# A change to a kernel

A Trainium2 kernel in raw Bass. Each change is traced through the code before it is run; then its result is given, and at the end why.

## The inputs

The reference program's inputs, by name, type and shape:

~~~text
L0_attn_x: float32 [32, 256, 128]
L0_attn_wq: float32 [128, 1024]
L0_attn_wk_down: float32 [128, 64]
L0_attn_wv_down: float32 [128, 64]
L0_attn_wk_up: float32 [32, 128]
L0_attn_wv_up: float32 [32, 128]
L0_attn_wo: float32 [1024, 128]
L0_ffn_switch_w: float32 [128, 8]
L0_ffn_switch_b: float32 [8]
L0_ffn_w1: float32 [8, 128, 512]
L0_ffn_b1: float32 [8, 512]
L0_ffn_w2: float32 [8, 512, 128]
L0_ffn_b2: float32 [8, 128]
L1_attn_w_qkv: float32 [384, 128]
L1_attn_w_out: float32 [128, 128]
L1_attn_b_out: float32 [128]
L1_ffn_w_gate: int32 [384, 128]
L1_ffn_w_up: int32 [384, 128]
L1_ffn_w_down: int32 [128, 384]
L2_attn_ln_gamma: float32 [128]
L2_attn_ln_beta: float32 [128]
L2_attn_W_in: float32 [128, 512]
L2_attn_b_in: float32 [512]
L2_attn_conv_w: float32 [256, 3]
L2_attn_conv_b: float32 [256]
L2_attn_W_delta: float32 [256, 256]
L2_attn_b_delta: float32 [256]
L2_attn_W_out: float32 [256, 128]
L2_attn_b_out: float32 [128]
L2_ffn_W1: float32 [8, 512, 128]
L2_ffn_b1: float32 [8, 512]
L2_ffn_W2: float32 [8, 128, 512]
L2_ffn_b2: float32 [8, 128]
L3_attn_w_in: float32 [256, 128]
L3_attn_b_in: float32 [256]
L3_attn_w_a: float32 [128, 1, 32]
L3_attn_b_a: float32 [128]
L3_attn_w_b: float32 [128, 1, 32]
L3_attn_b_b: float32 [128]
L3_attn_w_out: float32 [128, 256]
L3_attn_b_out: float32 [128]
L3_ffn_wqkv: float32 [2, 128, 1536]
L3_ffn_q_scale: float32 [2, 64]
L3_ffn_k_scale: float32 [2, 64]
L3_ffn_wo: float32 [2, 512, 128]
L3_ffn_ln_g: float32 [2, 128]
L3_ffn_ln_b: float32 [2, 128]
L3_ffn_w1: float32 [2, 128, 682]
L3_ffn_b1: float32 [2, 682]
L3_ffn_w2: float32 [2, 341, 128]
L3_ffn_b2: float32 [2, 128]
~~~

## The kernel

This version passes the check below. Parts that the changes do not touch are left out, as marked.

~~~python
import itertools
from contextlib import ExitStack
from dataclasses import dataclass
import numpy as np
import concourse.bass as bass
from concourse import mybir
F32 = mybir.dt.float32
I32 = mybir.dt.int32
U32 = mybir.dt.uint32
BF16 = mybir.dt.bfloat16
ALU = mybir.AluOpType
ACT = mybir.ActivationFunctionType
AX = mybir.AxisListType
P = 128
B, T = 32, 256
N = B * T
C = 512
ROUNDS = N // (2 * C)
# ... lines 19 to 21 left out
PRIME = 64
HEADS, N_KV, LAT = 8, 2, 32
EXPERTS, FF0 = 8, 512
FT0 = FF0 // P
TOK = N // P
# ... lines 27 to 32 left out
BLK = 32
class Step:
    def __init__(self, sem, by):
        self.sem, self.by, self.base, self.per = sem, by, by * PRIME, 0
        self.inc = (sem, by)
    def at(self, i, n=0):
        first = self.base + (n + 1) * self.by
        return (self.sem, i * (self.per * self.by) + first)
# ... lines 41 to 46 left out
            STEPS[name].base += (name in self.early) * per * STEPS[name].by
    def __exit__(self, *_):
        for name, per in self.per.items():
            STEPS[name].base += self.rounds * per * STEPS[name].by
            STEPS[name].per = 0
STEPS = {}
NUMBER = []
COMPUTE = [
    "mean", "centered", "squared", "variance", "deviation", "logged", "scaled", "normed", "copied",
    "projected", "freed_act", "freed_dve", "scores", "masked", "rowmax", "exps", "turned", "turned_sb",
    "mixed", "rowsum", "widened", "attended", "table", "sumsq", "rnorm", "straight", "crossed", "rotated", "unit",
    "up", "act_a", "act_b", "gated", "down", "silu", "weighed", "added", "prep", "prep_sb",
    "m1", "m2", "m3", "m4", "v1", "v2", "v3", "v4", "v5", "v6", "v7", "v8", "v9", "a1", "a2", "a3",
    "a4", "g1", "g2", "g3", "g4", "g5", "t_add", "first",
    "spread", "spread_sb", "q_ps", "q_sb", "k_ps", "k_sb", "v_ps", "v_sb", "o_ps", "o_sb",
    "v_mixed", "rawmax", "qt_ps", "qt_sb", "kt_ps", "kt_sb", "ot_ps", "ot_sb",
    "value_ps", "high_ps", "padded", "tapped", "convolved", "value", "gate_ps", "gate", "delta_ps", "tanh", "delta", "b_scan", "swept", "both", "fused", "gelu",
    "kv_ps", "k_exp", "k_relu", "q_exp", "q_relu", "k_phi", "q_phi", "heads_ps", "k_sum", "k_heads", "kv_heads", "num_ps",
    "den_ps", "den", "z_inv",
# ... lines 66 to 69 left out
def cols(i, u, width, parts=2):
    return bass.ds(i * (parts * width) + u * width, width)
def build(nc, a, out):
    ctx = ExitStack()
    with ctx:
# ... lines 75 to 78 left out
        for n in COMPUTE:
            STEPS[n] = Step(ctx.enter_context(nc.semaphore(n)), 1)
        for n in MOVES:
            STEPS[n] = Step(ctx.enter_context(nc.semaphore(n)), 16)
        for n in X_MOVES:
            STEPS[n] = Step(ctx.enter_context(nc.semaphore(n)), 16)
            STEPS[n].base = 0
        for n in POOL_MOVES:
            STEPS[n] = Step(ctx.enter_context(nc.semaphore(n)), 16)
            STEPS[n].base = 0
        m = {
# ... lines 90 to 92 left out
            "ident": keep("ident", [P, P]),
# ... lines 94 to 99 left out
        ps = ctx.enter_context(nc.psum_tensor("banks", [P, 8, C], F32))
# ... lines 101 to 123 left out
def on_chip(nc, mem):
    NUMBER.append(len(NUMBER))
    return lambda name, *shape, dt=F32: mem.enter_context(nc.sbuf_tensor(f"{name}_{NUMBER[-1]}", list(shape), dt))
def carve(area, *shapes):
    views, at = [], 0
# ... lines 129 to 136 left out
    S = STEPS
# ... lines 138 to 140 left out
def bank(ps, n, *shape):
    size = int(np.prod(shape))
    v = ps[:, n, 0:size]
    if len(shape) == 1:
        return v
    names = "abc"[:len(shape)]
    return v.rearrange(f"p ({' '.join(names)}) -> p {' '.join(names)}", **dict(zip(names[1:], shape[1:])))
def start(nc, m, a):
    S = STEPS
    with nc.Block() as block:
# ... lines 151 to 158 left out
        def _(pool):
            pool.memset(m["ident"][:], 0.0).then_inc(S["g1"].sem, 1)
# ... lines 161 to 169 left out
            for qb in range(2):
                pool.affine_select(out=m["causal"][:, qb, :], in_=m["causal"][:, qb, :], compare_op=ALU.is_ge,
                                   fill=NEG, base=qb * P, pattern=[[-1, T]], channel_multiplier=1)
                last = pool.affine_select(out=m["band"][:, qb, :], in_=m["band"][:, qb, :], compare_op=ALU.is_ge,
# ... lines 174 to 182 left out
def layer_norm(nc, ps, m, src, dst, ahead=(), clear=()):
    S, W = STEPS, 4
    R = N // (W * C)
    with ExitStack() as mem:
        buf = on_chip(nc, mem)
# ... lines 188 to 241 left out
def norm_pair(nc, ps, m, src, dst, dst2, gb):
    S, R, W = STEPS, 2 * ROUNDS, 4
    with ExitStack() as mem:
        buf = on_chip(nc, mem)
        rows, rows2 = buf("ln_rows", P, 3, W, P), buf("ln_rows2", P, 3, W, P)
        st, mv = buf("ln_stats", P, 2, 2, W, 6), buf("ln_moments", P, 2, R, W, 2)
        rs, shift = buf("ln_scale", P, 2, R, W), buf("ln_shift", P, R, W)
# ... lines 249 to 252 left out
        with Stage(1, mean=R, squared=R, variance=R, logged=R, deviation=R, centered=R, scaled=R, copied=R, normed=R // 2,
# ... lines 254 to 281 left out
            def _(dve):
                for n in range(R + 4):
                    if n < R:
                        dve.wait_ge(*S["mean"].at(0, n))
                        for t in range(W):
                            last = dve.bn_stats(st[:, 0, n % 2, t], ps[:, n % 3, t * P:(t + 1) * P])
                        last.then_inc(*S["squared"].inc)
                        dve.wait_ge(*S["squared"].at(0, n))
                        for t in range(W):
                            last = dve.bn_aggr(mv[:, 0, n, t], st[:, 0, n % 2, t])
# ... lines 292 to 297 left out
                    if 0 <= n - 2 < R:
                        c = n - 2
                        dve.wait_ge(*S["scaled"].at(0, c))
                        for t in range(W):
                            last = dve.bn_stats(st[:, 1, c % 2, t], rows[:, c % 3, t])
                        last.then_inc(*S["m3"].inc)
                        dve.wait_ge(*S["m3"].at(0, c))
                        for t in range(W):
                            last = dve.bn_aggr(mv[:, 1, c, t], st[:, 1, c % 2, t])
# ... lines 307 to 312 left out
            def _(act):
                act.preload_act_table_set("natural_log_exp_and_others")
                for n in range(R + 6):
# ... lines 316 to 320 left out
                    if 0 <= n - 1 < R:
# ... lines 322 to 326 left out
                        for t in range(W):
                            last = act.activation(rows[:, c % 3, t], ps[:, c % 3, t * P:(t + 1) * P], ACT.Identity,
# ... lines 329 to 346 left out
            def _(pool):
                for c in range(R):
# ... lines 349 to 351 left out
                    for t in range(W):
                        last = pool.tensor_scalar(rows2[:, c % 3, t], rows[:, c % 3, t], mv[:, 1, c, t, 0:1],
# ... lines 354 to 358 left out
def shift_in(pool, dst, src, i, u, width, free, parts=2, first=None):
    S = STEPS
    seqs = width // T
    pool.wait_ge(*free)
    pool.wait_ge(S["first"].sem, PRIME)
    for b in range(seqs):
        at = (i * (parts * width) + u * width if first is None else first) + b * T
        pool.tensor_copy(dst[0:64, b, :], src[0:64, bass.ds(at, T)])
        last = pool.tensor_copy(dst[64:128, b, 1:T], src[64:128, bass.ds(at, T - 1)])
# ... lines 368 to 372 left out
def written_out(rounds, lead, tail, body):
    for i in range(-lead, rounds + tail):
        body(i)
def there(i, n, per, rounds):
    return not isinstance(i, int) or 0 <= i * per + n < rounds * per
def first_layer(nc, ps, m, a):
    with ExitStack() as mem:
        buf = on_chip(nc, mem)
# ... lines 381 to 386 left out
        with ExitStack() as early:
            up_w, bias2 = on_chip(nc, early)("w1b1", P, EXPERTS, FF0 + FT0), on_chip(nc, early)("b2", P, EXPERTS, P)
            late = m["s"][:, N // 2:].rearrange("p (e f) -> p e f", e=EXPERTS)
            with ExitStack() as rows_mem:
                rows = on_chip(nc, rows_mem)("token_rows", P, TOK, P)
# ... lines 392 to 409 left out
def first_norm(nc, ps, m, a, r, w, rows, sorted_x):
    S, R = STEPS, ROUNDS * 2
    with ExitStack() as mem:
        buf = on_chip(nc, mem)
        xc, sq, sd = buf("ln_xc", P, 4, C), buf("ln_sq", P, 4, C), buf("ln_sd", P, 2, C)
        both, sb, zeros = buf("ident_switch", P, P + EXPERTS), buf("switch_b", P, EXPERTS), buf("zero_rows", P, 8, P)
# ... lines 416 to 426 left out
        with Stage(R, mean=1, centered=1, squared=1, variance=1, logged=1, deviation=1, normed=1, turned=1, turned_sb=1,
# ... lines 428 to 430 left out
                pool.tensor_copy(both[:, 0:P], m["ident"][:])
# ... lines 432 to 444 left out
            def _(pe):
                pe.wait_ge(S["g5"].sem, S["g5"].base + 1)
                for c in range(R + 4):
# ... lines 448 to 459 left out
                    if c >= 4:
                        pe.wait_ge(*S["normed"].at(c, -4))
                        pe.wait_ge(*S["v1"].at(c, -6))
                        for k in range(4):
                            b, at = tile_bank(c, k)
                            first = (c - 4) * C + k * P
                            mm = pe.matmul(ps[:, b, at:at + P + EXPERTS], m["xn"][:, first:first + P], both[:],
                                           start=True, stop=True)
                        mm.then_inc(*S["turned"].inc)
            @block.scalar
            def _(act):
                act.preload_act_table_set("natural_log_exp_and_others")
                for c in range(R + 2):
# ... lines 473 to 476 left out
                    if c >= 2:
# ... lines 478 to 482 left out
                        act.activation(sd[:, c % 2], sd[:, c % 2], ACT.Exp, scale=-0.5).then_inc(*S["deviation"].inc)
            @block.vector
            def _(dve):
                for c in range(R + 5):
# ... lines 487 to 491 left out
                    if 5 <= c:
# ... lines 493 to 495 left out
                        dve.wait_ge(*S["turned"].at(n, 0))
                        if n == 0:
                            dve.wait_ge(*early_in)
                        dve.tensor_copy(rows[:, 4 * n:4 * n + 4].rearrange("p (b k) d -> p b k d", b=2), got[:, :, :, 0:P])\
                            .then_inc(*S["turned_sb"].inc)
                        dve.tensor_tensor(r["lg"][:, 4 * n:4 * n + 4].rearrange("p (b k) e -> p b k e", b=2), got[:, :, :, P:],
                                          sb[:].unsqueeze(1).unsqueeze(1).to_broadcast([P, 2, 2, EXPERTS]), ALU.add)\
# ... lines 503 to 509 left out
        with Stage(1, prep=1, prep_sb=1), nc.Block() as block:
# ... lines 511 to 519 left out
            def _(dve):
                low, high, causal = slice(0, 64), slice(64, P), m["causal"]
                dve.tensor_scalar(w["hide"][low, 0], causal[low, 0, 0:P], -1e30, None, ALU.max)
                dve.tensor_scalar(w["hide"][low, 1], causal[low, 1, 64:64 + P], -1e30, None, ALU.max)
                dve.tensor_scalar(w["hide"][high, 0], causal[high, 0, 64:64 + P], -1e30, None, ALU.max)
                dve.tensor_scalar(w["hide"][high, 1], causal[high, 0, 0:P], -1e30, None, ALU.max)
                dve.tensor_copy(w["one"][:], m["ident"][:])
                for c in range(2):
                    dve.tensor_copy(w["wk"][:, c], wkd[:, c * LAT:(c + 1) * LAT].unsqueeze(1).to_broadcast([P, 4, LAT]))
                dve.wait_ge(*S["prep"].at(0, 0))
                dve.tensor_scalar(w["wq"][:].rearrange("p c l -> p (c l)"), ps[:, 0, 0:2 * P], float(P) ** -0.5, None,
                                  ALU.mult)
                dve.tensor_copy(w["wv"][:], bank(ps, 1, 2, P)).then_inc(*S["prep_sb"].inc)
def latent_attention(nc, ps, m, w, first_pair, pairs, move, weights):
    S = STEPS
    W = 3 * P
    with ExitStack() as mem:
        buf = on_chip(nc, mem)
# ... lines 538 to 590 stand in the diff
                                      wide[:, qb, c * P:(c + 1) * P], m["ident"][:])
            mm.then_inc(*S["spread"].inc)
        def pe_project(pe, i, n, w, name):
            for c in range(2):
                mm = pe.matmul(ps[:, 7, c * T:(c + 1) * T], w(c), xf[:, n % 2], start=True, stop=True)
            mm.then_inc(*S[name].inc)
        def pe_out(pe, i, n):
            pe.wait_ge(*S["attended"].at(i, n))
            for c in range(2):
                mm = pe.matmul(ps[:, 7, 0:T], wv[:, c], ot[:, c], start=(c == 0), stop=(c == 1))
            mm.then_inc(*S["o_ps"].inc)
        def pe_v(pe, i, n):
            for tb in range(2):
# ... lines 604 to 642 stand in the diff
                for i in range(-1, pairs + 1):
                    for u in range(2):
                        if here(i, u - 1, 2):
                            pool.wait_ge(*S["rowsum"].at(i, u - 1))
                            pool.wait_ge(*S["spread"].at(i, u - 2))
                            pool.tensor_copy(wide[:].rearrange("p q (h l) -> p (q h) l", l=LAT),
                                             rs[:].rearrange("p q h -> p (q h)").unsqueeze(2)
                                             .to_broadcast([P, 2 * HEADS, LAT])).then_inc(*S["widened"].inc)
                        if here(i, u + 2, 2):
                            at = (i * 2 + 2 * first_pair + u + 2) * T
                            pool.wait_ge(*S["v_ps"].at(i, u))
                            pool.tensor_copy(xf[:, u], m["xn"][:, at:at + T]).then_inc(*S["copied"].inc)
                        if here(i, u, 2):
                            for t in itertools.islice(tiles, TOK // (2 * pairs) - 1):
                                move(pool, t)
                            if here(i, u + 1, 2):
                                pool.wait_ge(*S["q_sb"].at(i, u + 1))
                            move(pool, next(tiles))
                pool.wait_ge(*S["moved0"].at(0, TOK - 1))
            @block.sync
            def _(sp):
                for dst, src in weights:
                    sp.dma_start(dst, src).then_inc(S["loaded"].sem, 16)
                sp.wait_ge(S["loaded"].sem, S["loaded"].base + 16 * len(weights))
# ... lines 667 to 744 stand in the diff
def route(nc, ps, r):
    S = STEPS
    E = EXPERTS
    with ExitStack() as mem:
        buf = on_chip(nc, mem)
        ints = buf("iotas_i", P, E + TOK + TILES + 8, dt=I32)
        nums = buf("iotas", P, E + TOK + TILES + 8)
        rank, starts, tile_no = nums[:, 0:E], nums[:, E:E + TOK], nums[:, E + TOK:]
        before, ones = buf("before", P, P), buf("ones", P, E * TOK)
        mx, oh, ex, big = buf("top", P, TOK), buf("chosen", P, TOK, E), buf("ex", P, TOK, E), buf("first_top", P, TOK)
        cnt, cum, pos = buf("count", P, E, TOK), buf("cum_count", P, E, TOK), buf("pos", P, E, TOK)
        ends, tiles, rows, adj = buf("row_ends", P, E + 1), buf("tile_ends", P, E + 1), buf("rows", P, E), buf("adj", P, E)
# ... lines 757 to 760 left out
        with Stage(1, v1=25, a1=1, m1=1), nc.Block() as block:
# ... lines 762 to 782 left out
            def _(act):
                act.wait_ge(*S["v1"].at(0, 1))
                act.activation(ex[:], lg[:], ACT.Exp).then_inc(*S["a1"].inc)
            @block.vector
            def _(dve):
                dve.wait_ge(S["g5"].sem, S["g5"].base + 2)
                done = S["v1"].inc
                dve.tensor_reduce(mx[:], lg[:], AX.X, ALU.max).then_inc(*done)
# ... lines 791 to 797 left out
                dve.tensor_reduce(big[:], oh[:], AX.X, ALU.max).then_inc(*done)
# ... lines 799 to 802 left out
                dve.tensor_reduce(mx[:], ex[:], AX.X, ALU.add).then_inc(*done)
                dve.wait_ge(*S["v1"].at(0, 5))
                dve.reciprocal(r["prob"][:], mx[:]).then_inc(*done)
                dve.wait_ge(*S["m1"].at(0, 0))
                dve.tensor_copy(cnt[:], bank(ps, 3, TOK, E).rearrange("p k e -> p e k")).then_inc(*done)
# ... lines 808 to 814 left out
                dve.tensor_tensor(rows[:], ends[:, 1:], ends[:, 0:E], ALU.subtract).then_inc(*done)
# ... lines 816 to 848 left out
    S = STEPS
    G, LAG = TILES // 4, 2
    with ExitStack() as mem:
        buf = on_chip(nc, mem)
        xs, xt, ys = buf("rows_in", P, 3, 4, P), buf("rows_turned", P, 2, C), buf("rows_out", P, 2, 4, P)
        w1, w2, hs = buf("w1b1_now", P, 2, FF0 + FT0), buf("w2b2_now", P, 4, FF0 + P), buf("hidden", P, 4, FT0, P)
        with Stage(1, turned=G, copied=G, up=TILES, gated=TILES, act_a=TILES, down=TILES, added=TILES, g1=TILES, g2=TILES,
                   fetched0=G // 3, fetched1=G // 3, fetched2=G // 3, stored0=G // 2, stored1=G // 2), nc.Block() as block:
# ... lines 857 to 928 left out
                    dve.tensor_copy(xt[:, g % 2], ps[:, 0]).then_inc(*S["copied"].inc)
# ... lines 930 to 946 left out
def gate_tokens(nc, ps, m, r, got):
    S, R = STEPS, ROUNDS * 2
    with ExitStack() as mem:
        gate = on_chip(nc, mem)("gate", P, 2, C)
        with Stage(R, silu=1, turned=1, weighed=1, added=1), nc.Block() as block:
            @block.scalar
            def _(act):
                act.preload_act_table_set("silu_and_others")
                for c in range(R):
                    for k in range(4):
                        t = 4 * c + k
                        last = act.activation(got[:, t], got[:, t], ACT.Silu, scale=r["prob"][:, t:t + 1])
# ... lines 959 to 982 left out
def linear_attention(nc, ps, m, weights, ahead):
    S, R = STEPS, 2 * ROUNDS
    KV_AT, Q_AT, HEADS_AT, DEN_AT, OUT_AT = 0, 2, 3, 5, 6
    with ExitStack() as mem:
        buf = on_chip(nc, mem)
        wq, wout, bout = weights
        blocks = buf("blocks", P, P)
# ... lines 990 to 1151 left out
    S, R = STEPS, 2 * ROUNDS
# ... lines 1153 to 1155 left out
        buf = on_chip(nc, mem)
# ... lines 1157 to 1238 left out
def scan_mixer(nc, ps, m, weights):
    S, R = STEPS, 2 * ROUNDS
    IT = INNER // P
    E = T + 1
    with ExitStack() as mem:
        buf = on_chip(nc, mem)
# ... lines 1245 to 1413 left out
    S = STEPS
# ... lines 1415 to 1417 left out
        buf = on_chip(nc, mem)
# ... lines 1419 to 1435 left out
                            sp.wait_ge(S["first"].sem, PRIME)
# ... lines 1437 to 1480 left out
HEAD = 10
def conv_weights(nc, mem, m, area, a):
    buf = on_chip(nc, mem)
    head = carve(area, (HEAD, 2, P))[0]
# ... lines 1485 to 1487 left out
    pairs = [(win, a["L3_attn_w_in"].rearrange("p (q e) -> p q e", q=2)),
             (wout, a["L3_attn_w_out"].rearrange("(q p) h -> p q h", p=P)),
             (bi[:], a["L3_attn_b_in"]), (bo[:], column(a["L3_attn_b_out"]))]
    W = 3 * BLK
# ... lines 1492 to 1504 left out
def conv_mixer(nc, ps, m, weights, ahead):
    S = STEPS
    SEQS, K = 16, T // BLK
    R = B // SEQS
    ZS, OUTS = SEQS, SEQS // 2
    CS = C // (SEQS * K)
    SETS = BLK // CS
    with ExitStack() as mem:
        buf = on_chip(nc, mem)
        head, rest, bi, bt, bo, win, wout = weights
# ... lines 1515 to 1567 left out
                        act.wait_ge(S["first"].sem, PRIME)
# ... lines 1569 to 1615 left out
def local_attention(nc, ps, m, weights, ahead, ffn_weights, after, out):
    S = STEPS
    QW = HEADS * DH
    R = TOK // 4
    with ExitStack() as mem:
        buf = on_chip(nc, mem)
        wqkv, wo, rope, qks = weights
        tab = buf("rope_scaled", P, 2, 4, DH)
        hide, one = buf("hide", P, 2, 2, P, dt=BF16), buf("ident_bf", P, P, dt=BF16)
# ... lines 1625 to 1627 left out
        qt, kt = buf("qt", P, 2, 4, P), buf("kt", P, 2, 4, T)
        va, vm = buf("v_tok", P, 4, QW), buf("v_mixed", P, QW)
        pr, pt = buf("probs", P, 2, HEADS, P), buf("probs_t", P, 2, C)
        nr, nm = buf("minus_raw", P, HEADS), buf("minus_max", P, 2, HEADS)
        sums, rs = buf("row_sums", P, 2, HEADS), buf("inv_sums", P, HEADS)
        o, ot = buf("attended_tok", P, QW), buf("ot", P, 4, P)
# ... lines 1634 to 1643 left out
        def here(i, n, per=4):
            return there(i, n, per, R)
# ... lines 1646 to 1660 left out
        def pe_scores(pe, i, k):
            tb, b0 = k % 2, 2 * (k % 2)
            pe.wait_ge(*S["qt_sb"].at(i, k))
            pe.wait_ge(*S["kt_sb"].at(i, k))
            pe.wait_ge(*S["exps"].at(i, 2 * (k - 2) + 1))
            for par in range(2):
                rows = slice(64 * par, 64 * par + 64)
                for w in range(2):
                    pe.matmul(bank(ps, b0 + par, 4, P)[64 * w:64 * w + 64], one[rows, rows],
                              hide[rows, tb, w:w + 1].to_broadcast([64, 4, P]), start=True, stop=False)
            keys = kt[:, k // 2].rearrange("p c (w t) -> p c w t", t=WINDOW)
            for c in range(4):
                for par in range(2):
                    rows = slice(64 * par, 64 * par + 64)
                    for w in range(2):
                        if tb == 0:
                            near = keys[rows, c, 0:2]
                        else:
                            near = keys[rows, c, 2:4] if w else keys[rows, c, 2:0:-1]
                        mm = pe.matmul(ps[64 * w:64 * w + 64, b0 + par, c * P:(c + 1) * P],
                                       qt[rows, k % 2, c, 64 * w:64 * w + 64], near, start=False, stop=(c == 3))
            mm.then_inc(*S["scores"].inc)
        def pe_turn(pe, i, k, h):
            pe.wait_ge(*S["exps"].at(i, 2 * k + h))
            pe.wait_ge(*S["turned_sb"].at(i, 2 * k + h - 1))
            for n in range(4):
                mm = pe.transpose(ps[:, 4, n * P:(n + 1) * P], pr[:, k % 2, 4 * h + n], m["ident"][:])
            mm.then_inc(*S["turned"].inc)
        def pe_mix(pe, i, k, h):
            tb = k % 2
            pe.wait_ge(*S["turned_sb"].at(i, 2 * k + h))
            if h == 0:
                pe.wait_ge(*S["attended"].at(i, k - 1))
                pe.wait_ge(*S["v_sb"].at(i, k))
                if tb:
                    pe.wait_ge(*S["v_mixed"].at(i, k // 2))
            for n in range(4):
                at = slice((4 * h + n) * DH, (4 * h + n + 1) * DH)
                for w in range(2):
                    mm = pe.matmul(ps[64 * w:64 * w + 64, 5, at], pt[:, h, n * P + 64 * w:n * P + 64 * w + 64],
                                   vm[:, at] if tb and not w else va[:, k % 4, at], start=True, stop=True)
            mm.then_inc(*S["mixed"].inc)
        def pe_project(pe, i, k, n, j, name):
            pe_free(pe, i, k, j)
            w = "qkv".index(name) * QW
            pe.wait_ge(*S["copied"].at(i, n // 2))
            pe.matmul(ps[:, misc(k, j)], hf[:, n // 2 % 2, 0, n % 2 * P:(n % 2 + 1) * P], wqkv[:, w:w + QW],
                      start=True, stop=True).then_inc(*S[name + "_ps"].inc)
# ... lines 1709 to 1719 left out
        per.update(copied=2, v_mixed=2, exps=8, turned=8, turned_sb=8, mixed=8)
# ... lines 1721 to 1749 left out
                def slot(i, k):
                    if here(i, k + 1):
                        heads = by_head(st[:, (k + 1) % 4, QW:])
                        pool.wait_ge(*S["rnorm"].at(i, k + 1))
                        pool.wait_ge(*S["rotated"].at(i, k + 1))
                        pool.tensor_tensor(heads, heads, rn[:, (k + 1) % 4, 8:].unsqueeze(2).to_broadcast([P, HEADS, DH]),
                                           ALU.mult).then_inc(*S["unit"].inc)
                    if here(i, k + 2):
                        pool.wait_ge(*S["q_sb"].at(i, k + 2))
                        pool.wait_ge(*S["k_sb"].at(i, k + 2))
                        pool.wait_ge(*S["rotated"].at(i, k))
                        cross(i, k, 0)
                        if here(i, k):
                            pool.wait_ge(*S["rowmax"].at(i, k))
                        cross(i, k, 1).then_inc(*S["crossed"].inc)
                    if k % 2 and here(i, k):
                        pool.wait_ge(*S["v_sb"].at(i, k))
                        pool.wait_ge(*S["mixed"].at(i, 2 * (k - 2) + 1))
                        if here(i, k + 1):
                            pool.wait_ge(*S["unit"].at(i, k + 1))
                        if here(i, k + 2):
                            pool.wait_ge(*S["crossed"].at(i, k + 2))
                        pool.tensor_copy(vm[0:64], va[0:64, k % 4])
                        pool.tensor_copy(vm[64:128], va[64:128, k % 4 - 1]).then_inc(*S["v_mixed"].inc)
                        pool.wait_ge(*S["v_mixed"].at(i, k // 2))
                    if k % 2 == 0 and here(i, k + 4):
                        first = (i * 2 + k // 2 + 2) * T
                        pool.wait_ge(*S["unit"].at(i, k + 1))
                        pool.wait_ge(*S["crossed"].at(i, k + 2))
                        shift_in(pool, hf[:, k // 2], m["xn"], i, 0, T, S["v_ps"].at(i, k + 1), first=first)
                        pool.wait_ge(*S["copied"].at(i, k // 2 + 2))
# ... lines 1781 to 1784 left out
                def slot(i, k):
                    if here(i, k):
                        pe_scores(pe, i, k)
                    if here(i, k + 1):
                        pe_turn_qk(pe, i, k, QT_AT, "qt")
                    if here(i, k - 3):
                        pe_free(pe, i, k, OUT_AT)
                        pe.wait_ge(*S["ot_sb"].at(i, k - 3))
                        for c in range(4):
                            mm = pe.matmul(ps[:, misc(k, OUT_AT), 0:P], wo[:, c], ot[:, c], start=(c == 0), stop=(c == 3))
                        mm.then_inc(*S["o_ps"].inc)
                    if here(i, k + 3):
                        pe_project(pe, i, k, k + 3, Q_AT, "q")
                    if here(i, k - 1):
                        pe_turn(pe, i, k - 1, 0)
                    if here(i, k + 1):
                        pe_turn_qk(pe, i, k, KT_AT, "kt")
                    if here(i, k + 3):
                        pe_project(pe, i, k, k + 3, K_AT, "k")
                    if here(i, k - 1):
                        pe_turn(pe, i, k - 1, 1)
                    if here(i, k + 1):
                        pe_project(pe, i, k, k + 1, V_AT, "v")
                    if here(i, k - 2):
                        pe_free(pe, i, k, OT_AT)
                        pe.wait_ge(*S["attended"].at(i, k - 2))
                        for c in range(4):
                            mm = pe.transpose(ps[:, misc(k, OT_AT), c * P:(c + 1) * P], o[:, c * P:(c + 1) * P],
                                              m["ident"][:])
                        mm.then_inc(*S["ot_ps"].inc)
                    if here(i, k - 1):
                        pe_mix(pe, i, k - 1, 0)
                        pe_mix(pe, i, k - 1, 1)
# ... lines 1818 to 1821 left out
                def exps(i, k, heads):
                    for head in heads:
                        c, par = divmod(head, 2)
                        last = act.activation(pr[:, k % 2, head], ps[:, 2 * (k % 2) + par, c * P:(c + 1) * P], ACT.Exp,
                                              scale=rn[:, k % 4, head:head + 1], bias=nm[:, k % 2, 4 * par + c:4 * par + c + 1],
                                              accum_out=sums[:, k % 2, head:head + 1])
                    return last
# ... lines 1829 to 1858 left out
                        exps(i, k, range(2, 4)).then_inc(*S["exps"].inc)
# ... lines 1860 to 1876 left out
                        exps(i, k, range(4, 8)).then_inc(*S["exps"].inc)
# ... lines 1878 to 1891 left out
                dve.tensor_copy(one[:], m["ident"][:]).then_inc(S["g5"].sem, 1)
                dve.wait_ge(S["g5"].sem, S["g5"].base + 3)
                def turned(i, k, h):
                    dve.wait_ge(*S["turned"].at(i, 2 * k + h))
                    dve.wait_ge(*S["mixed"].at(i, 2 * (k - 1) + h))
                    dve.tensor_copy(pt[:, h], ps[:, 4]).then_inc(*S["turned_sb"].inc)
# ... lines 1898 to 1922 left out
                        dve.wait_ge(S["first"].sem, PRIME)
# ... lines 1924 to 1954 left out
    buf = on_chip(nc, mem)
# ... lines 1956 to 1969 left out
def gelu_ffn(nc, ps, m, mem, weights, ready, LR, out, hs_home, h_home, rows_home, wide_home):
    S, R = STEPS, 2 * ROUNDS
    FT = 3
    OUT_AT, ROWS_AT, BACK_AT = 7, 0, 1
    GATE_AT, UP_AT = (3, 5), (4, 6)
    buf = on_chip(nc, mem)
    w1, w2, b1, b2, gb = weights
    hs, h, rows = carve(hs_home, (3, 2, T))[0], carve(h_home, (4, C))[0], carve(rows_home, (2, 4, P))[0]
    gg, hd, gate = carve(wide_home, (3, C), (3, C), (2, C))
    st, mv = buf("ln_stats", P, 2, 4, 6), buf("ln_moments", P, R, 4, 2)
    rs, shift = buf("ln_scale", P, R, 4), buf("ln_shift", P, R, 4)
# ... lines 1981 to 1997 left out
        pool.memset(hs[:], 0.0).then_inc(S["first"].sem, 1)
        pool.wait_ge(S["first"].sem, S["first"].base + 1)
# ... lines 2000 to 2186 left out
~~~

## The check

Each version is built for the chip and then run in the instruction-level simulator with its race detector on. The run must end, and the outputs must be finite and agree with the reference within bounds. A version can fail by a data race, a semaphore race, a deadlock, NaN or inf, wrong values, a read of memory that it has not written, or a refusal by the build. The simulator fills memory that was never written with NaN and refuses most reads of bytes that still belong to an earlier tile. The race detector takes semaphore waits and drains, with what follows from them, as order. Queue order serves between TensorE's matmuls and transposes, except in the row-tile case below; on another engine it does not order a compute instruction's write after an earlier compute instruction's read, whatever the distance. It also counts as data races, when nothing orders them, two engines on one PSUM bank and 32-partition quadrant, reads included; two matmuls from different row tiles of one tiling mode into one bank and quadrant; and two Pool instructions in which different Q7 cores both read or both write the same 16 partitions, the cores being counted from each operand's start partition. A wait on an engine's compute instruction covers its earlier compute instructions. Most reads of SBUF or PSUM bytes last written under another tensor's name are refused, padding included.

## Change 1, to the kernel above

~~~diff
--- before.py
+++ after.py
@@ -538,53 +538,55 @@
         wq, wk, wv, wvd, hide, one = (w[n] for n in ("wq", "wk", "wv", "wvd", "hide", "one"))
         xf = buf("xf", P, 2, T)
         qt, kt, v = buf("qt", P, 2, 2, T), buf("kt", P, 2, 2, T), buf("v_tok", P, 2, 2, N_KV * LAT)
-        pr, nm, pt = buf("probs", P, 2, 2, W), buf("minus_max", P, 2, 2, 2), buf("probs_t", P, 4, 2, W)
+        pr, nm, pt = buf("probs", P, 2, 4, W), buf("minus_max", P, 2, 2, 2, 2), buf("probs_t", P, 2, 4, W)
         sums, rs = buf("row_sums", P, 2, 2, HEADS), buf("inv_sums", P, 2, HEADS)
         wide = buf("inv_wide", P, 2, HEADS * LAT)
         rt, ot = buf("inv_spread", P, 2 * T), buf("ot", P, 2, T)
         def here(i, n, per):
             return there(i, n, per, pairs)
-        def pe_scores(pe, i, j):
-            u, c, s = j % 8 // 4, j % 4 // 2, j % 2
-            pe.wait_ge(*S["exps"].at(i, j - 2))
-            if j % 4 == 0:
-                pe.wait_ge(*S["k_sb"].at(i, j // 4))
-                pe.wait_ge(*S["q_sb"].at(i, j // 4))
-            b0 = 2 * s
-            for e in range(2):
-                rows = slice(32 * (2 * s + e), 32 * (2 * s + e) + 32)
-                pe.matmul(ps[:, b0 + e, P:W], qt[rows, u, c, P:T], kt[rows, u, c, :], start=True, stop=False)
-            for e in range(2):
-                rows = slice(32 * (2 * s + e), 32 * (2 * s + e) + 32)
-                pe.matmul(ps[:, b0 + e, 0:P], qt[rows, u, c, 0:P], kt[rows, u, c, 0:P], start=False, stop=False)
-            for e in range(2):
-                rows = slice(64 * e, 64 * e + 64)
-                for h in range(2):
-                    mm = pe.matmul(bank(ps, b0 + e, 3, P)[64 * h:64 * h + 64, ::2], one[rows, rows],
-                                   hide[rows, h:h + 1].to_broadcast([64, 2, P]), start=False, stop=True)
-            mm.then_inc(*S["scores"].inc)
-        def pe_turn(pe, i, j):
-            pe.wait_ge(*S["exps"].at(i, j))
-            pe.wait_ge(*S["turned_sb"].at(i, j - 1))
-            for e in range(2):
-                for k in range(3):
-                    mm = pe.transpose(ps[:, 4 + e, k * P:(k + 1) * P], pr[:, j % 2, e, k * P:(k + 1) * P], m["ident"][:])
+        def blocks(x, g, t):
+            return x[:, g % 2].rearrange("p h w -> p (h w)")[:, 4 * t * P:4 * (t + 1) * P]
+        def pe_scores(pe, i, g):
+            u, c = g % 4 // 2, g % 2
+            pe.wait_ge(*S["exps"].at(i, g - 1))
+            if c == 0:
+                pe.wait_ge(*S["k_sb"].at(i, g // 2))
+                pe.wait_ge(*S["q_sb"].at(i, g // 2))
+            for r in range(4):
+                rows = slice(32 * r, 32 * r + 32)
+                pe.matmul(ps[:, r, P:W], qt[rows, u, c, P:T], kt[rows, u, c, :], start=True, stop=False)
+            for r in range(4):
+                rows = slice(32 * r, 32 * r + 32)
+                pe.matmul(ps[:, r, 0:P], qt[rows, u, c, 0:P], kt[rows, u, c, 0:P], start=False, stop=False)
+            for s in range(2):
+                for e in range(2):
+                    rows = slice(64 * e, 64 * e + 64)
+                    for h in range(2):
+                        mm = pe.matmul(bank(ps, 2 * s + e, 3, P)[64 * h:64 * h + 64, ::2], one[rows, rows],
+                                       hide[rows, h:h + 1].to_broadcast([64, 2, P]), start=False, stop=True)
+                mm.then_inc(*S["scores"].inc)
+        def pe_turn(pe, i, g, t):
+            pe.wait_ge(*S["turned_sb"].at(i, 3 * g + t - 2))
+            for k in range(4):
+                mm = pe.transpose(ps[:, 4 + (g + t) % 2, k * P:(k + 1) * P], blocks(pr, g, t)[:, k * P:(k + 1) * P],
+                                  m["ident"][:])
             mm.then_inc(*S["turned"].inc)
         def pe_mix(pe, i, g):
             u, c = g % 4 // 2, g % 2
-            pe.wait_ge(*S["turned_sb"].at(i, 2 * g + 1))
-            pe.wait_ge(*S["v_sb"].at(i, g // 2))
+            pe.wait_ge(*S["turned_sb"].at(i, 3 * g + 2))
             if c == 0:
+                pe.wait_ge(*S["v_sb"].at(i, g // 2))
                 pe.wait_ge(*S["attended"].at(i, g // 2 - 1))
             for kb in range(2):
                 for r in range(4):
                     mm = pe.matmul(ps[32 * r:32 * r + 32, 6, c * T + kb * P:(c + 1) * T], v[:, u, kb, c * LAT:(c + 1) * LAT],
-                                   pt[:, (2 * g + r // 2) % 4, r % 2, kb * T:T + kb * P], start=(kb == 0), stop=(kb == 1))
+                                   pt[:, g % 2, r, kb * T:T + kb * P], start=(kb == 0), stop=(kb == 1))
             mm.then_inc(*S["mixed"].inc)
         def pe_spread(pe, i, n):
             pe.wait_ge(*S["widened"].at(i, n))
-            if here(i, n + 2, 2):
-                pe.wait_ge(*S["k_sb"].at(i, n + 2))
+            pe.wait_ge(*S["o_sb"].at(i, n - 1))
+            if here(i, n + 1, 2):
+                pe.wait_ge(*S["v_sb"].at(i, n + 1))
             for c in range(2):
                 for qb in range(2):
                     mm = pe.transpose(ps[:, 7, (2 * c + qb) * P:(2 * c + qb + 1) * P],
@@ -604,39 +606,42 @@
                 mm = pe.matmul(ps[:, 7, T + tb * 64:T + (tb + 1) * 64], xf[:, n % 2, tb * P:(tb + 1) * P], wvd[:],
                                start=True, stop=True)
             mm.then_inc(*S["v_ps"].inc)
-        names = dict(copied=2, scores=8, rowmax=8, exps=8, turned=8, turned_sb=8, mixed=4, rowsum=2, widened=2, spread=2,
+        names = dict(copied=2, scores=8, rowmax=16, exps=4, turned=12, turned_sb=12, mixed=4, rowsum=2, widened=2, spread=2,
                      spread_sb=2, attended=2, q_ps=2, q_sb=2, k_ps=2, k_sb=2, v_ps=2, v_sb=2, o_ps=2, o_sb=2)
         with Stage(pairs, **names), Stage(1, moved0=TOK), nc.Block() as block:
             @block.tensor
             def _(pe):
-                def body(i):
-                    for t in range(8):
-                        u, at = t // 4, t % 4
-                        if here(i, t + 1, 8):
-                            pe_scores(pe, i, t + 1)
-                        if here(i, t - 1, 8):
-                            pe_turn(pe, i, t - 1)
-                        if t % 2 and here(i, (t - 3) // 2, 4):
-                            pe_mix(pe, i, (t - 3) // 2)
-                        if at == 0 and here(i, u - 1, 2):
-                            pe_spread(pe, i, u - 1)
-                        if at == 1 and here(i, u + 1, 2):
-                            pe.wait_ge(*S["k_sb"].at(i, u + 1))
+                def slot(i, g):
+                    u = g // 2
+                    if here(i, g - 2, 4):
+                        pe_mix(pe, i, g - 2)
+                    if here(i, g, 4):
+                        pe_scores(pe, i, g)
+                    if here(i, g - 1, 4):
+                        pe_turn(pe, i, g - 1, 0)
+                        pe_turn(pe, i, g - 1, 1)
+                    if g % 2 == 0 and here(i, u - 1, 2):
+                        pe_spread(pe, i, u - 1)
+                    if g % 2 == 1 and here(i, u + 1, 2):
+                        pe.wait_ge(*S["k_sb"].at(i, u + 1))
+                        pe_project(pe, i, u + 1, lambda c: wq[:, c], "q_ps")
+                    if here(i, g - 1, 4):
+                        pe_turn(pe, i, g - 1, 2)
+                    if g % 2 == 0 and here(i, u + 1, 2):
+                        pe.wait_ge(*S["copied"].at(i, u + 1))
+                        if here(i, u - 1, 2):
                             pe.wait_ge(*S["spread_sb"].at(i, u - 1))
-                            pe_project(pe, i, u + 1, lambda c: wq[:, c], "q_ps")
-                        if at == 2:
-                            if here(i, u + 1, 2):
-                                pe.wait_ge(*S["q_sb"].at(i, u + 1))
-                            if here(i, u - 1, 2):
-                                pe_out(pe, i, u - 1)
-                            if here(i, u + 1, 2):
-                                pe_v(pe, i, u + 1)
-                        if at == 3 and here(i, u + 2, 2):
-                            pe.wait_ge(*S["o_sb"].at(i, u - 1))
-                            pe.wait_ge(*S["v_sb"].at(i, u + 1))
-                            pe.wait_ge(*S["copied"].at(i, u + 2))
-                            pe_project(pe, i, u + 2, lambda c: wk[:, c].rearrange("p r l -> p (r l)"), "k_ps")
-                written_out(pairs, 1, 1, body)
+                        elif here(i, u, 2):
+                            pe.wait_ge(*S["v_sb"].at(i, u))
+                        pe_project(pe, i, u + 1, lambda c: wk[:, c].rearrange("p r l -> p (r l)"), "k_ps")
+                    if g % 2 == 1:
+                        if here(i, u + 1, 2):
+                            pe.wait_ge(*S["q_sb"].at(i, u + 1))
+                        if here(i, u - 1, 2):
+                            pe_out(pe, i, u - 1)
+                        if here(i, u + 1, 2):
+                            pe_v(pe, i, u + 1)
+                written_out(pairs, 1, 1, lambda i: [slot(i, g) for g in range(4)])
             @block.gpsimd
             def _(pool):
                 tiles = iter(range(TOK))
@@ -667,78 +672,84 @@
             @block.scalar
             def _(act):
                 act.preload_act_table_set("exp_and_others")
-                def exps(i, j):
-                    u, c, s = j % 8 // 4, j % 4 // 2, j % 2
-                    act.wait_ge(*S["rowmax"].at(i, j))
-                    act.wait_ge(*S["turned"].at(i, j - 2))
-                    if j % 4 == 0:
-                        act.wait_ge(*S["rowsum"].at(i, j // 4 - 2))
-                    for e in range(2):
-                        head = 4 * c + 2 * s + e
+                def exps(i, g):
+                    u, c = g % 4 // 2, g % 2
+                    act.wait_ge(*S["turned"].at(i, 3 * (g - 2) + 2))
+                    if c == 0:
+                        act.wait_ge(*S["rowsum"].at(i, g // 2 - 2))
+                    for s in range(2):
                         for qb in range(2):
                             span = slice(qb * P, P + qb * T)
-                            last = act.activation(pr[:, j % 2, e, span], ps[:, 2 * s + e, span], ACT.Exp,
-                                                  bias=nm[:, s, qb, e:e + 1], accum_out=sums[:, u, qb, head:head + 1])
+                            act.wait_ge(*S["rowmax"].at(i, 4 * g + 2 * s + qb))
+                            for e in range(2):
+                                head = 4 * c + 2 * s + e
+                                last = act.activation(pr[:, g % 2, 2 * s + e, span], ps[:, 2 * s + e, span], ACT.Exp,
+                                                      bias=nm[:, g % 2, s, qb, e:e + 1],
+                                                      accum_out=sums[:, u, qb, head:head + 1])
                     last.then_inc(*S["exps"].inc)
-                def body(i):
-                    for t in range(8):
-                        u, at = t // 4, t % 4
-                        if here(i, t, 8):
-                            exps(i, t)
-                        if at == 0 and here(i, u - 1, 2):
-                            act.wait_ge(*S["spread"].at(i, u - 1))
-                            act.wait_ge(*S["attended"].at(i, u - 2))
-                            act.activation(rt[:], ps[:, 7], ACT.Copy).then_inc(*S["spread_sb"].inc)
-                        if at == 1 and here(i, u + 1, 2):
-                            act.wait_ge(*S["q_ps"].at(i, u + 1))
-                            act.wait_ge(*S["scores"].at(i, 4 * u - 1))
-                            act.activation(qt[:, 1 - u], bank(ps, 7, 2, T), ACT.Copy).then_inc(*S["q_sb"].inc)
-                        if at == 2:
-                            if here(i, u - 1, 2):
-                                act.wait_ge(*S["o_ps"].at(i, u - 1))
-                            if here(i, u + 1, 2):
-                                act.wait_ge(*S["v_ps"].at(i, u + 1))
-                                act.wait_ge(*S["mixed"].at(i, 2 * u - 1))
-                                act.activation(v[:, 1 - u], ps[:, 7, T:T + P].rearrange("p (t l) -> p t l", t=2),
-                                               ACT.Copy).then_inc(*S["v_sb"].inc)
-                            if here(i, u - 1, 2):
-                                act.wait_ge(S["first"].sem, PRIME)
-                                act.activation(m["s"][:, bass.ds((i * 2 + 2 * first_pair + u - 1) * T, T)], ps[:, 7, 0:T], ACT.Copy)\
-                                    .then_inc(*S["o_sb"].inc)
-                written_out(pairs, 1, 1, body)
+                def slot(i, g):
+                    u = g // 2
+                    if g % 2 == 0 and here(i, u, 2):
+                        act.wait_ge(*S["v_ps"].at(i, u))
+                        act.wait_ge(*S["mixed"].at(i, 2 * (u - 2) + 1))
+                        act.activation(v[:, u % 2], ps[:, 7, T:T + P].rearrange("p (t l) -> p t l", t=2),
+                                       ACT.Copy).then_inc(*S["v_sb"].inc)
+                    if g % 2 == 0 and here(i, u - 2, 2):
+                        act.wait_ge(*S["o_ps"].at(i, u - 2))
+                        act.wait_ge(S["first"].sem, PRIME)
+                        act.activation(m["s"][:, bass.ds((i * 2 + 2 * first_pair + u - 2) * T, T)], ps[:, 7, 0:T], ACT.Copy)\
+                            .then_inc(*S["o_sb"].inc)
+                    if g % 2 == 1 and here(i, u + 1, 2):
+                        act.wait_ge(*S["k_ps"].at(i, u + 1))
+                        act.activation(kt[:, 1 - u], bank(ps, 7, 2, T), ACT.Copy).then_inc(*S["k_sb"].inc)
+                    if here(i, g, 4):
+                        exps(i, g)
+                written_out(pairs, 1, 1, lambda i: [slot(i, g) for g in range(4)])
             @block.vector
             def _(dve):
-                def rowmax(i, j):
-                    s = j % 2
-                    dve.wait_ge(*S["scores"].at(i, j))
-                    dve.wait_ge(*S["exps"].at(i, j - 2))
-                    dve.tensor_reduce(nm[:, s, 0], ps[:, 2 * s:2 * s + 2, 0:P], AX.X, ALU.max, negate=True)
-                    dve.tensor_reduce(nm[:, s, 1], ps[:, 2 * s:2 * s + 2, P:W], AX.X, ALU.max, negate=True)\
-                        .then_inc(*S["rowmax"].inc)
-                def body(i):
-                    for t in range(8):
-                        u, at = t // 4, t % 4
-                        if at == 0 and here(i, u - 1, 2):
-                            dve.wait_ge(*S["exps"].at(i, t - 1))
-                            dve.wait_ge(*S["widened"].at(i, u - 2))
-                            dve.reciprocal(rs[:], sums[:, 1 - u]).then_inc(*S["rowsum"].inc)
-                        if at == 2 and here(i, u - 1, 2):
-                            dve.wait_ge(*S["mixed"].at(i, 2 * u - 1))
-                            dve.wait_ge(*S["spread_sb"].at(i, u - 1))
-                            dve.wait_ge(*S["o_ps"].at(i, u - 2))
-                            dve.tensor_tensor(ot[:], bank(ps, 6, 2, T), rt[:].rearrange("p (c t) -> p c t", c=2), ALU.mult)\
-                                .then_inc(*S["attended"].inc)
-                        if here(i, t + 1, 8):
-                            rowmax(i, t + 1)
-                        if here(i, t - 1, 8):
-                            dve.wait_ge(*S["turned"].at(i, t - 1))
-                            dve.wait_ge(*S["mixed"].at(i, (t - 5) // 2))
-                            dve.tensor_copy(pt[:, (t - 1) % 4], ps[:, 4:6, 0:W]).then_inc(*S["turned_sb"].inc)
-                        if at == 3 and here(i, u + 2, 2):
-                            dve.wait_ge(*S["k_ps"].at(i, u + 2))
-                            dve.wait_ge(*S["scores"].at(i, t))
-                            dve.tensor_copy(kt[:, u], bank(ps, 7, 2, T)).then_inc(*S["k_sb"].inc)
-                written_out(pairs, 1, 1, body)
+                def rowmax(i, g, s, qb):
+                    if qb == 0:
+                        dve.wait_ge(*S["scores"].at(i, 2 * g + s))
+                        dve.wait_ge(*S["exps"].at(i, g - 2))
+                    dve.tensor_reduce(nm[:, g % 2, s, qb], ps[:, 2 * s:2 * s + 2, qb * P:P + qb * T], AX.X, ALU.max,
+                                      negate=True).then_inc(*S["rowmax"].inc)
+                def turned(i, g, t):
+                    dve.wait_ge(*S["turned"].at(i, 3 * g + t))
+                    if t == 0:
+                        dve.wait_ge(*S["mixed"].at(i, g - 2))
+                    dve.tensor_copy(blocks(pt, g, t), ps[:, 4 + (g + t) % 2]).then_inc(*S["turned_sb"].inc)
+                def slot(i, g):
+                    u = g // 2
+                    if g % 2 == 0 and here(i, u - 1, 2):
+                        dve.wait_ge(*S["exps"].at(i, g - 1))
+                        dve.wait_ge(*S["widened"].at(i, u - 2))
+                        dve.reciprocal(rs[:], sums[:, 1 - u]).then_inc(*S["rowsum"].inc)
+                    if g % 2 == 1 and here(i, u - 1, 2):
+                        dve.wait_ge(*S["mixed"].at(i, 2 * u - 1))
+                        dve.wait_ge(*S["spread_sb"].at(i, u - 1))
+                        dve.wait_ge(*S["o_ps"].at(i, u - 2))
+                        dve.tensor_tensor(ot[:], bank(ps, 6, 2, T), rt[:].rearrange("p (c t) -> p c t", c=2), ALU.mult)\
+                            .then_inc(*S["attended"].inc)
+                    if here(i, g, 4):
+                        rowmax(i, g, 0, 0)
+                        rowmax(i, g, 0, 1)
+                    if here(i, g - 1, 4):
+                        turned(i, g - 1, 0)
+                    if here(i, g, 4):
+                        rowmax(i, g, 1, 0)
+                    if g % 2 == 0 and here(i, u - 1, 2):
+                        dve.wait_ge(*S["spread"].at(i, u - 1))
+                        dve.wait_ge(*S["attended"].at(i, u - 2))
+                        dve.tensor_copy(rt[:], ps[:, 7]).then_inc(*S["spread_sb"].inc)
+                    if g % 2 == 1 and here(i, u + 1, 2):
+                        dve.wait_ge(*S["q_ps"].at(i, u + 1))
+                        dve.tensor_copy(qt[:, 1 - u], bank(ps, 7, 2, T)).then_inc(*S["q_sb"].inc)
+                    if here(i, g, 4):
+                        rowmax(i, g, 1, 1)
+                    if here(i, g - 1, 4):
+                        turned(i, g - 1, 1)
+                        turned(i, g - 1, 2)
+                written_out(pairs, 1, 1, lambda i: [slot(i, g) for g in range(4)])
         S["loaded"].base += 16 * len(weights)
 def tile_rows(dram, first, count):
     return dram[:].rearrange("(t p) d -> p t d", p=P)[:, bass.ds(first, count), :]
~~~

### Trace

1. Hunks in order.
   - Buffers: `pr` becomes [P,2,4,W], `nm` [P,2,2,2,2], `pt` [P,2,4,W].
   - `pe_scores` handles four heads into banks 0 to 3 and increments `scores` per `s`. `pe_turn` uses banks 4/5 in 512-column blocks and drops its `exps` wait. `pe_mix` counts `turned_sb` by 3. `pe_spread` waits `o_sb` and `v_sb`.
   - `names`: `rowmax=16, exps=4, turned=12, turned_sb=12`.
   - PE body: order of bank 7 users.
   - ACT: `exps` waits per `(s, qb)`. It now does the `kt` copy and no longer the `rt` and `qt` copies.
   - DVE: `rowmax` per `(s, qb)`, `turned` per block, and the `rt` and `qt` copies.

2. Shapes and space. `pr` grows from 2·2·384·4 = 6144 to 12288 bytes per partition; `pt` stays at 12288; `nm` doubles from 32 to 64 bytes. The SBUF total cannot be formed from the printed lines. `blocks(x, g, t)` covers columns 512t to 512t+511 of 4·384 = 1536, so t = 0..2 tiles it exactly. The `nm` slice in `rowmax` is [P,2], matching a reduce of two banks over X.

3. Counts per round. There are 4 groups; each gives 2 `scores`, 4 `rowmax`, 1 `exps`, 3 turns and 3 copies. Over two units that makes 8, 16, 4, 12, 12, which agrees with `names` (`scores=8` unchanged).

4. Bank 7 chain. Slot 2u: `pe_spread(u-1)`, then the k projection of u+1. Slot 2u+1: the q projection, `pe_out(u-1)`, `pe_v(u+1)`. Could a writer overrun a reader?
   - Spread waits `o_sb` n-1 and `v_sb` n+1; k waits `spread_sb`, or `v_sb(u)` when there is no earlier unit; q waits `k_sb`; out and v wait `q_sb`.
   - In the tail, with no u+1, `pe_out` waits `attended`, behind the DVE wait on `spread_sb(u-1)`. At i = -1, g = 2 there is no earlier user in this stage. Closed by those lines.

5. Reused operand slots.
   - `kt[:, 1-u]`: the last reader is scores of group 2u-1. ACT waits `k_ps(u+1)`, issued after scores(2u), and matmuls complete in program order. Closed.
   - `qt[:, 1-u]`: `q_ps(u+1)` gives the same cover.
   - `v[:, u%2]`: `mixed` 2(u-2)+1 covers the last reader.

6. Banks 4 and 5. The parity of 3g+t equals that of g+t, so the banks alternate. `turned_sb` at 3g+t-2 is the previous user of that bank. For `pt`, `mixed(g-2)` at t = 0 protects the slot; for `pr`, `turned` at 3(g-2)+2 does.

7. Deadlock, one middle slot, g even. DVE: `rowsum` needs exps(g-1). `rowmax(g,0,*)` needs scores(g), which need exps(g-1). `turned(g-1,0)` needs PE's first turn. `spread_sb` needs the spread, which needs `widened` (Pool, after `rowsum`) and ACT's `v_sb(u)` and `o_sb(u-2)`, both ahead of exps(g) in ACT's slot. PE's turn t = 2 waits `turned_sb` 3(g-1), which DVE reaches before `spread_sb`. No cycle appears; `move` is left out and cannot be followed.

8. ACT against DVE in banks 0 to 3. The DVE order in group 0 is `rowmax(0,0,0)`, then `rowmax(0,0,1)`, each with its own `.then_inc(*S["rowmax"].inc)`. The first reads `ps[:, 0:2, 0:P]`, the second `ps[:, 0:2, P:W]` (columns 128 to 383). Both touch banks 0 and 1 on all four quadrants.
   - ACT, g = 0, s = 0, qb = 0 waits `rowmax` at index 4·0+0+0, which is base + 1. It then runs `act.activation(..., ps[:, 0, 0:128], ACT.Exp, ...)` for e = 0 and the same on bank 1 for e = 1.
   - Base + 1 is reached when the first reduce completes; the second needs base + 2. So does anything hold the second reduce until these activations finish, or the activations until it has finished?
   - `rowmax(0,0,1)` has qb = 1 and makes no wait at all. ACT waits for index 1 only later, before qb = 1. Neither direction is ordered.

9. Does reading alone, at disjoint columns, count? A bank of one partition is 2 KiB, 512 fp32, so columns 0 to 127 and 128 to 383 are one bank. The Trainium skill's PSUM page states that two engines on the same bank and quadrant collide, ScalarE reads with VectorE reads included, whether on the same bytes or disjoint columns. The check's detector counts reads too. Removed order: the former `exps` waited a single `rowmax(i, j)`, incremented by the second reduce, so both reduces were behind it. The new split removes that cover.

10. The same pair at s = 1: after index 2, ACT reads banks 2 and 3 for qb = 0 while `rowmax(g,1,1)` reads them at P:W. For g = 0 DVE has little between them, as `turned(-1, ...)` is not `here`. For later g, `turned(g-1,0)` and `spread_sb` or `q_sb` sit elsewhere, but still no wait ties `rowmax(g,1,1)` to those activations. The fault thus recurs in every group.

11. The removed `exps` wait in `pe_turn`. In a middle slot PE has passed `pe.wait_ge(*S["exps"].at(i, g - 1))` in `pe_scores(g)` before turning g-1. At i = pairs, g = 0, `here(i, 0, 4)` is false, since 4·pairs < 4·pairs fails, so scores and that wait are skipped. `here(i, -1, 4)` is true, so `pe_turn(pe, i, -1, 0)` and t = 1 run.
    - Their waits are `turned_sb` at -5 and -4, the copies of the group before last. `pe_mix(-2)` adds `turned_sb` -4, `v_sb` -1 and `attended` -2.
    - The DVE copies behind those follow `rowmax` of the last group but not its `exps`. Only t = 2, through `turned_sb` -3 after DVE's `rowsum` wait, is covered. Turns 0 and 1 read `pr` unordered against ACT's writes: a second race, in SBUF, at the tail.

12. Remaining places. The `scores` increment after s = 0 lets DVE read banks 0 and 1 while PE writes 2 and 3: different banks. Each score row tile r writes only bank r, and each 64-row mask tile e only banks e and 2+e, so no two row tiles of one mode share a bank. `pe_mix` waits `v_sb` only for c = 0; c = 1 comes later on PE and uses the same unit's `v`. Closed.

13. Weighing. No build refusal or deadlock follows from the printed lines. Step 8 is unordered on every schedule and is met in group 0 of the first call; step 11 comes only at the tail. The forecast is a data race: a PSUM bank conflict between ScalarE's exps and VectorE's second row-maximum on banks 0 and 1.

Verdict before the run: it fails with a data race (chance of passing: 3 in 100).

### Result

The version failed with a data race.

~~~text
PsumBankConflict: PSUM bank conflict (core 0): Activation READ(banks) and the earlier DVE READ(banks) both use PSUM bank 0, partitions 0-31, and nothing orders them: the earlier instruction is DVE instruction #101 and engine Activation is only synchronized with DVE instructions through #100.
Prior Instruction I-3443 : DVE TensorReduce out=[dt.float32@minus_max_6_set+2:[[16, 128], [1, 2]]] in=[dt.float32@banks_set+128:[[4096, 128], [512, 2], [1, 256]]] op=AluOpType.max axis=AxisListType.X negate=True  update:S[rowmax]++1
Current Instruction I-2884 : ACT Activation wait:S[rowmax]>=65 out=[dt.float32@probs_6_set:[[3072, 128], [1, 128]], dt.float32@row_sums_6_set:[[32, 128], [1, 1]]] in=[dt.float32@banks_set:[[4096, 128], [1, 128]], dt.float32@minus_max_6_set:[[16, 128], [1, 1]], 1, 0] func=ActivationFunctionType.Exp 
~~~

## Trying a fix

Step 8 holds: `rowmax>=65` is `PRIME` plus 1, covering DVE through #100, `rowmax(0,0,0)`; unordered #101, I-3443, is `rowmax(0,0,1)` on bank 0. ACT I-2884 needs both reduces first. One wait per `s` also closes step 10; `pe_turn` regains `exps` for step 11.

~~~diff
--- before.py
+++ after.py
@@ -567,4 +567,6 @@
                 mm.then_inc(*S["scores"].inc)
         def pe_turn(pe, i, g, t):
+            if t == 0:
+                pe.wait_ge(*S["exps"].at(i, g))
             pe.wait_ge(*S["turned_sb"].at(i, 3 * g + t - 2))
             for k in range(4):
@@ -679,7 +681,7 @@
                         act.wait_ge(*S["rowsum"].at(i, g // 2 - 2))
                     for s in range(2):
+                        act.wait_ge(*S["rowmax"].at(i, 4 * g + 2 * s + 1))
                         for qb in range(2):
                             span = slice(qb * P, P + qb * T)
-                            act.wait_ge(*S["rowmax"].at(i, 4 * g + 2 * s + qb))
                             for e in range(2):
                                 head = 4 * c + 2 * s + e
~~~

Each ACT group now starts after both reductions of its two banks, while at s = 0 DVE may still read the other pair. The final `exps` increment already needed index `4 * g + 3`, so the earlier wait adds no apparent cycle. The `pe_turn` wait repeats one made by `pe_scores` except at the tail, where the last `exps` is independent of it. Counts and space stay unchanged. A race or stall hidden in the left-out `move` remains the main risk. Chance of passing: 86 in 100.

The patched version passed the check.

The run confirms that the patched version, not run on a chip, passes with `4 * g + 2 * s + 1`. The patch cures the fault: both reduces of a bank pair precede its activations. It gives up the overlap of qb = 0 activations with the second reduce, and at s = 1 they also follow the `spread_sb` or `q_sb` copy where there is one. The `pe_turn` hunk was not tested alone. No other printed place needs mending.

## Why change 1 failed

The check and the Trainium skill's PSUM page give the rule: two engines on one bank and quadrant must be ordered, reads and disjoint columns included. Before the change, the single `rowmax` increment after both reduces protected these lines. A run on a chip could be harmed wherever the two reads overlap: the page has ScalarE-read with VectorE-read raising `PSUM_COLLISION`, with colliding readers mostly getting wrong data.

The trace in hindsight. The forecast was right, and steps 8 and 9 decided it. One detail of step 10 is false: the `spread_sb` or `q_sb` copy does not sit elsewhere, since `slot` places it exactly between `rowmax(i, g, 1, 0)` and `rowmax(i, g, 1, 1)`. Also, `turned(i, g - 1, 0)` comes before both of them, so its absence in group 0 is not the reason that little lies between them. The step's conclusion stands, because those copies wait only `spread`, `attended` or `q_ps`, and none of these depends on the `exps` of group g.

The first result settles the doubt whether reads at disjoint columns count. Step 10's conclusion, the repeat at s = 1, agrees with the code, but the failing run stopped before it. Step 11's second race also holds in the code and was not reported by a run. The patched version has neither: its `rowmax` wait covers s = 1 too, and `if t == 0` in `pe_turn` adds the `exps` wait. Its pass also settles two things left open for the printed lines: the left-out `move` of step 7 brings no deadlock in the check, and the SBUF total of step 2 is accepted by the build.

To carry over. When one increment after several reads of a PSUM bank is split into one per read, check that each of those reads is still ordered, one way or the other, against every access of the other engine to that bank in the same 32-partition quadrant, even where both sides only read and their columns differ.
